# Causal masking and row maxima of the attention scores, and the source of the Exp scale

A Trainium2 kernel in raw Bass, reviewed for correctness before it was run.

## The reference

~~~python
import numpy as np
import jax
import jax.numpy as jnp
def _softmax(x, axis=-1):
    return jax.nn.softmax(x, axis=axis)
def _gelu(x):
    return jax.nn.gelu(x, approximate=True)
def _silu(x):
    return jax.nn.silu(x)
def _sigmoid(x):
    return jax.nn.sigmoid(x)
def _layernorm(x, axis=-1, eps=1e-05):
    m = jnp.mean(x, axis=axis, keepdims=True)
    v = jnp.var(x, axis=axis, keepdims=True)
    return (x - m) / jnp.sqrt(v + eps)
def _scatter_add(tgt, idx, src, axis=0):
    return tgt.at[idx].add(src)
def _segment_sum(src, seg, n):
    return jax.ops.segment_sum(src, seg, n)
kernel_name = 'mk_seq_preln_d1_jaxref_r4_b359d8'
def setup_inputs(seed: int=0):
    np.random.seed(seed)
    _w = jnp.asarray
    def _L0_attn_setup():
        import jax, jax.numpy as jnp
        import numpy as np
        import math
        N_HEAD = 16
        ROPE_BASE = 10000.0
        def _rope_as_in_source(x):
            B, H, T, hd = x.shape
            theta = 1.0 / ROPE_BASE ** (jnp.arange(0, hd, 2, dtype=jnp.float32) / hd)
            ang = jnp.arange(H, dtype=jnp.float32)[:, None] * theta[None, :]
            cos = jnp.cos(ang)[None, :, None, :]
            sin = jnp.sin(ang)[None, :, None, :]
            xr = x.reshape(B, H, T, hd // 2, 2)
            out = jnp.stack([xr[..., 0] * cos - xr[..., 1] * sin, xr[..., 1] * cos + xr[..., 0] * sin], axis=-1)
            return out.reshape(B, H, T, hd)
        key = jax.random.key(seed)
        ks = jax.random.split(key, 5)
        B, T, C = (2, 512, 256)
        s = 0.02
        return {'x': jax.random.normal(ks[0], (B, T, C), dtype=jnp.float32), 'W_attn': jax.random.normal(ks[1], (C, 3 * C), dtype=jnp.float32) * s, 'b_attn': jnp.zeros((3 * C,), dtype=jnp.float32), 'W_proj': jax.random.normal(ks[2], (C, C), dtype=jnp.float32) * s, 'b_proj': jnp.zeros((C,), dtype=jnp.float32)}
    _L0_attn_in = _L0_attn_setup()
    def _L0_ffn_setup():
        import jax, jax.numpy as jnp
        import numpy as np
        EPS = 1e-05
        LN_EPS = 1e-05
        NUM_EXPERTS = 8
        TOP_K = 2
        HIDDEN = 256
        INTER = 512
        def _swiglu(x, wg, wu, wd):
            return jax.nn.silu(x @ wg) * (x @ wu) @ wd
        key = jax.random.key(seed)
        ks = jax.random.split(key, 10)
        B, S, H, I, E = (8, 1024, HIDDEN, INTER, NUM_EXPERTS)
        std_h = 1.0 / np.sqrt(H)
        std_i = 1.0 / np.sqrt(I)
        return {'x': jax.random.normal(ks[0], (B, S, H), dtype=jnp.float32), 'ln_scale': jnp.ones((H,), dtype=jnp.float32), 'ln_bias': jnp.zeros((H,), dtype=jnp.float32), 'gate_w': jax.random.normal(ks[1], (E, H), dtype=jnp.float32) * 0.01, 'Wg': jax.random.normal(ks[2], (E, H, I), dtype=jnp.float32) * std_h, 'Wu': jax.random.normal(ks[3], (E, H, I), dtype=jnp.float32) * std_h, 'Wd': jax.random.normal(ks[4], (E, I, H), dtype=jnp.float32) * std_i, 'sWg': jax.random.normal(ks[5], (H, I), dtype=jnp.float32) * std_h, 'sWu': jax.random.normal(ks[6], (H, I), dtype=jnp.float32) * std_h, 'sWd': jax.random.normal(ks[7], (I, H), dtype=jnp.float32) * std_i}
    _L0_ffn_in = _L0_ffn_setup()
    _d = {'L0_attn_x': _L0_attn_in['x'], 'L0_attn_W_attn': _L0_attn_in['W_attn'], 'L0_attn_b_attn': _L0_attn_in['b_attn'], 'L0_attn_W_proj': _L0_attn_in['W_proj'], 'L0_attn_b_proj': _L0_attn_in['b_proj'], 'L0_ffn_ln_scale': _L0_ffn_in['ln_scale'], 'L0_ffn_ln_bias': _L0_ffn_in['ln_bias'], 'L0_ffn_gate_w': _L0_ffn_in['gate_w'], 'L0_ffn_Wg': _L0_ffn_in['Wg'], 'L0_ffn_Wu': _L0_ffn_in['Wu'], 'L0_ffn_Wd': _L0_ffn_in['Wd'], 'L0_ffn_sWg': _L0_ffn_in['sWg'], 'L0_ffn_sWu': _L0_ffn_in['sWu'], 'L0_ffn_sWd': _L0_ffn_in['sWd']}
    _x0 = _d['L0_attn_x']
    _d['L0_attn_x'] = jax.random.normal(jax.random.fold_in(jax.random.key(seed), 1), (16, 512, 256), dtype=_x0.dtype)
    del _x0
    return _d
def reference(L0_attn_x, L0_attn_W_attn, L0_attn_b_attn, L0_attn_W_proj, L0_attn_b_proj, L0_ffn_ln_scale, L0_ffn_ln_bias, L0_ffn_gate_w, L0_ffn_Wg, L0_ffn_Wu, L0_ffn_Wd, L0_ffn_sWg, L0_ffn_sWu, L0_ffn_sWd):
    def _L0_attn_ref(x, W_attn, b_attn, W_proj, b_proj):
        import jax, jax.numpy as jnp
        import numpy as np
        import math
        N_HEAD = 16
        ROPE_BASE = 10000.0
        def _rope_as_in_source(x):
            B, H, T, hd = x.shape
            theta = 1.0 / ROPE_BASE ** (jnp.arange(0, hd, 2, dtype=jnp.float32) / hd)
            ang = jnp.arange(H, dtype=jnp.float32)[:, None] * theta[None, :]
            cos = jnp.cos(ang)[None, :, None, :]
            sin = jnp.sin(ang)[None, :, None, :]
            xr = x.reshape(B, H, T, hd // 2, 2)
            out = jnp.stack([xr[..., 0] * cos - xr[..., 1] * sin, xr[..., 1] * cos + xr[..., 0] * sin], axis=-1)
            return out.reshape(B, H, T, hd)
        B, T, C = x.shape
        H = N_HEAD
        hd = C // H
        qkv = x @ W_attn + b_attn
        q, k, v = jnp.split(qkv, 3, axis=2)
        q = q.reshape(B, T, H, hd).transpose(0, 2, 1, 3)
        k = k.reshape(B, T, H, hd).transpose(0, 2, 1, 3)
        v = v.reshape(B, T, H, hd).transpose(0, 2, 1, 3)
        q = _rope_as_in_source(q)
        k = _rope_as_in_source(k)
        att = jnp.einsum('bhqd,bhkd->bhqk', q, k) * (1.0 / math.sqrt(hd))
        causal = jnp.tril(jnp.ones((T, T), dtype=bool))
        att = jnp.where(causal[None, None, :, :], att, -jnp.inf)
        att = jax.nn.softmax(att, axis=-1)
        y = jnp.einsum('bhqk,bhkd->bhqd', att, v)
        y = y.transpose(0, 2, 1, 3).reshape(B, T, C)
        return y @ W_proj + b_proj
    def _L0_ffn_ref(x, ln_scale, ln_bias, gate_w, Wg, Wu, Wd, sWg, sWu, sWd):
        import jax, jax.numpy as jnp
        import numpy as np
        EPS = 1e-05
        LN_EPS = 1e-05
        NUM_EXPERTS = 8
        TOP_K = 2
        HIDDEN = 256
        INTER = 512
        def _swiglu(x, wg, wu, wd):
            return jax.nn.silu(x @ wg) * (x @ wu) @ wd
        B, S, H = x.shape
        xf = x.reshape(-1, H)
        mu = jnp.mean(xf, axis=-1, keepdims=True)
        var = jnp.var(xf, axis=-1, keepdims=True)
        xn = (xf - mu) * jax.lax.rsqrt(var + LN_EPS) * ln_scale + ln_bias
        logits = xn @ gate_w.T
        probs = jax.nn.softmax(logits, axis=-1)
        tk_probs, tk_idx = jax.lax.top_k(probs, TOP_K)
        tk_probs = tk_probs / (jnp.sum(tk_probs, axis=-1, keepdims=True) + EPS)
        onehot = tk_idx[..., None] == jnp.arange(NUM_EXPERTS)[None, None, :]
        w = jnp.sum(tk_probs[..., None] * onehot.astype(tk_probs.dtype), axis=1)
        out = _swiglu(xf, sWg, sWu, sWd)
        for e in range(NUM_EXPERTS):
            out = out + w[:, e:e + 1] * _swiglu(xf, Wg[e], Wu[e], Wd[e])
        return out.reshape(B, S, H)
    x = L0_attn_x
    x = x + _L0_attn_ref(_layernorm(x, axis=-1), L0_attn_W_attn, L0_attn_b_attn, L0_attn_W_proj, L0_attn_b_proj)
    x = x + _L0_ffn_ref(_layernorm(x, axis=-1), L0_ffn_ln_scale, L0_ffn_ln_bias, L0_ffn_gate_w, L0_ffn_Wg, L0_ffn_Wu, L0_ffn_Wd, L0_ffn_sWg, L0_ffn_sWu, L0_ffn_sWd)
    return x
_drawn_inputs = setup_inputs
def setup_inputs(seed=0):
    import zlib
    import numpy as np
    out = dict(_drawn_inputs(seed))
    spreads = {'L0_attn_b_attn': (0.0, 0.1),
     'L0_attn_b_proj': (0.0, 0.1),
     'L0_ffn_ln_scale': (1.0, 0.2),
     'L0_ffn_ln_bias': (0.0, 0.1)}
    factors = {}
    for name, (base, spread) in spreads.items():
        noise = np.random.default_rng([zlib.crc32(name.encode()), seed]).standard_normal(out[name].shape)
        drawn = base * np.exp(spread * noise) if base else spread * noise
        out[name] = jnp.asarray(drawn.astype(out[name].dtype))
    for name, factor in factors.items():
        out[name] = (out[name] * factor).astype(out[name].dtype)
    return out
~~~

## The kernel before

This version passed the check below.

Parts that the change does not touch are left out, as marked.

~~~python
from contextlib import ExitStack
import numpy as np
import concourse.bass as bass
from concourse import mybir
F32 = mybir.dt.float32
F32R = mybir.dt.float32r
F16 = mybir.dt.float16
BF16 = mybir.dt.bfloat16
I32 = mybir.dt.int32
ALU = mybir.AluOpType
ACT = mybir.ActivationFunctionType
AX_X = mybir.AxisListType.X
RMAX = bass.bass_isa.ReduceOp.max
P = 128
BEFORE_MAX = 38
EPS = 1e-5
X_SCALE = 2048.0
SHIFT_UNIT = 32768.0
MASKED = -1e30
DVE_LINKS = 18
class Count:
    def __init__(self, sem):
        self.sem, self.base, self.n = sem, 0, 0
    def link(self, engine, instruction):
        instruction.then_inc(self.sem, 1)
        self.n += 1
        engine.wait_ge(self.sem, self.base + self.n)
def some(value):
    return not isinstance(value, int) or value > 0
def build(nc, x, w_attn, b_attn, w_proj, b_proj, ln_scale, ln_bias, gate_w, Wg, Wu, Wd, sWg, sWu, sWd, rope, out):
    NTOK, C = x.shape
    T = 512
    NB = NTOK // T
    NT = T // P
    H = 16
    HD = C // H
    GH = 4
    NG = H // GH
    UN = 10
    LOADS = 18 * 16
    E = Wg.shape[0]
    HID = Wg.shape[2]
    TILES = NTOK // P
    BLOCKS = (2 * NTOK + E * (P - 1)) // P
    BLOCKS += BLOCKS % 2
    CC, HC = C // P, HID // P
    WG, WU, WD = 0, 2 * CC * HID, 4 * CC * HID
    SLOT = 4 * CC * HID + 2 * HC * C
    def scratch(name, shape, dt):
        return nc.dram_tensor(name, shape, dt, kind="Internal").ap()
    x1_d = scratch("x1_d", (NTOK, C), F32)
    xhl_d = scratch("xhl_d", (NTOK + P, 2 * C), F16)
    tok_d = scratch("tok_d", (P * BLOCKS, 2), I32)
    xv = x.rearrange("(b t p) c -> b p t c", t=NT, p=P)
    x1v = x1_d.rearrange("(b j t p) c -> b j p t c", j=2, t=2, p=P)
    xhlv = xhl_d[0:NTOK].rearrange("(b j t p) c -> b j p t c", j=2, t=2, p=P)
    with ExitStack() as ctx:
        def sb(name, shape, dt):
            return ctx.enter_context(nc.sbuf_tensor(name, shape, dt))
        ctx_a = ctx.enter_context(ExitStack())
        def sb_a(name, shape, dt):
            return ctx_a.enter_context(nc.sbuf_tensor(name, shape, dt))
        def sem(name):
            return ctx.enter_context(nc.semaphore(name))
        bank = [ctx.enter_context(nc.psum_tensor(f"bank{i}", [P, 512], F32)) for i in range(8)]
        ps_s, ps_t, ps_o, ps_q, ps_m, ps_y = bank[0:2], bank[2:4], bank[4], bank[5], bank[6], bank[7]
        ident_h = sb("ident_h", [P, P], F16)
        wsh = sb("wsh", [P, SLOT], F16)
        var_all = sb("var_all", [P, TILES], F32)
        early = sb("early", [P, SLOT // 2 + 3 * 256], F32)
        ident = sb("ident", [P, P], F32)
        ident_b = sb("ident_b", [P, P], BF16)
        mask = sb("mask", [P, P], BF16)
        one = sb("one", [P, 1], F32)
        neghalf = sb("neghalf", [P, 4], F32)
        top = sb("top", [P, 3, 4], F32)
        inv = sb("inv", [P, 3, 4], F32)
        wsc = sb("wsc", [P, 3, 4], F32)
        run3 = sb("run3", [P, 3], F32)
        silu_s = sb("silu_s", [P, 2], F32)
        h_s = sb("h_s", [P, 2], F32)
        y_s = sb("y_s", [P, 2], F32)
        lg_s = sb("lg_s", [P, 1], F32)
        gate_t = sb("gate_t", [P, CC, E], F32)
        gs_t = sb("gs_t", [P, 2 * CC, E], F32)
        gate_hl = sb("gate_hl", [P, 2, CC, E], F16)
        lns = sb("lns", [P, 2, CC], F32)
        ones_f = sb("ones_f", [P, P], F32)
        sgb = sb("sgb", [P, 2, E], F32)
        cs = sb_a("cs", [P, 2, 256], F32)
        bvb = sb_a("bvb", [P, C], F32)
# ... lines 92 to 101 left out
        qk_scale = sb_a("qk_scale", [P, 2], F32)
        exp_scale = sb_a("exp_scale", [P, 1], F32)
        rope_t = early[:, 9 * C:15 * C].rearrange("p (a k n) -> p a k n", a=2, k=3)
        x_in = sb_a("x_in", [P, 2, NT, C], F32)
# ... lines 106 to 112 left out
        qkh = sb_a("qkh", [P, 4, T], F16)
        qkl = sb_a("qkl", [P, 4, T], F16)
        q_op = sb_a("q_op", [P, H // 2, T], F16)
        k_op = sb_a("k_op", [P, H, T], F16)
        v_op = sb_a("v_op", [P, 2, NT, H, 32], F32)
        mx = sb_a("mx", [P, 2, NT, GH], F32)
        prob = sb_a("prob", [P, 2, UN, 512], F32)
        o_t = sb_a("o_t", [P, 2, NG, T], F32)
        rec = sb_a("rec", [P, 2, H], F32)
        y = sb_a("y", [P, 2, C], F32)
        y_t = sb_a("y_t", [P, 2, 2, P], F32)
        xres = sb_a("xres", [P, NT, C], F32)
        x1 = sb_a("x1", [P, 2, 2, C], F32)
        st6b = sb_a("st6b", [P, 2, 6], F32)
        mvb = sb_a("mvb", [P, 2, 2], F32)
        rstdb = sb_a("rstdb", [P, 2], F32)
        xf = sb_a("xf", [P, 2, C], F32)
        xhl = sb_a("xhl", [P, 2, 2, 2, C], F16)
        ctx_a.close()
        wbuf = sb("wbuf", [P, (E + 1) * SLOT], F16)
        wraw = wbuf[:].bitcast(F32).rearrange("p (s n) -> p s n", s=E + 1)
        xrow = sb("xrow", [P, 2, 2 * C], F16)
        xt = sb("xt", [P, 2, 2 * CC, P], F16)
        sg = sb("sg", [P, 2, HID], F32)
        hb = sb("hb", [P, HID], F32)
        hth = sb("hth", [P, HC, P], F16)
        htl = sb("htl", [P, HC, P], F16)
        ysb = sb("ysb", [P, 2, C], F32)
        x1t = sb("x1t", [P, 2, C], F32)
        spare = wbuf[:, (E - 1) * SLOT:]
        lrow = spare[:, 0:4 * 4 * 2 * C].rearrange("p (a t n) -> p a t n", a=4, t=4)
        xtl = spare[:, 4 * 4 * 2 * C:4 * 4 * 2 * C + 2 * 2 * 2 * CC * P].rearrange(
            "p (a t c n) -> p a t c n", a=2, t=2, c=2 * CC)
        zero_h = sb("zero_h", [P, 2 * C], F16)
        ones_b = sb("ones_b", [P, P], BF16)
        before_b = sb("before_b", [P, P], BF16)
        rvar = sb("rvar", [P, 2, TILES], F32)
# ... lines 150 to 153 left out
        oh = sb("oh", [P, 2, TILES, E], F32)
        sel = sb("sel", [P, TILES, E], BF16)
        m12 = sb("m12", [P, 4, TILES], F32)
        rw = sb("rw", [P, 6, TILES], F32)
# ... lines 158 to 163 left out
        slot_f = sb("slot_f", [P, 2, TILES], F32)
        slot_i = sb("slot_i", [P, 2, TILES], I32)
        row_i = sb("row_i", [P, 3, 2, TILES], I32)
        dest_i = sb("dest_i", [P, TILES, 2], I32)
        tok_w = sb("tok_w", [P, TILES, 2, 2], I32)
        tok_rows = sb("tok_rows", [P, BLOCKS, 2], I32)
        no_tok = sb("no_tok", [P, BLOCKS, 2], I32)
        row_w = sb("row_w", [P, BLOCKS], F32)
        blk_cmp = sb("blk_cmp", [1, BLOCKS, E - 1], F32)
        blk_f = sb("blk_f", [1, BLOCKS], F32)
        blk_off = sb("blk_off", [1, BLOCKS], I32)
        to_col = sb("to_col", [P, 2, 2], I32)
        tw_col = sb("tw_col", [P, 2, 4], I32)
        ga_col = sb("ga_col", [P, 2, 1], I32)
        ad_col = sb("ad_col", [P, 2, 1], I32)
        ps_g, ps_u, ps_h, ps_x, ps_z, ps_l = bank[0], bank[1], bank[2], bank[3], bank[4], bank[5]
        ps_x16 = ps_x[:].bitcast(F16)
# ... lines 181 to 196 left out
        S = {n: sem(n) for n in names}
# ... lines 198 to 201 left out
        XN_BANK, QK_BANK, V_BANK = (ps_q, ps_y), (ps_s[0], ps_s[1], ps_o, ps_q), ps_t
        LOOPS = (NB - 6) // 2
        EXP_AT, RANKS_AT = 15, 16
        LAG = 13
        MAXIMA, M_ROWS = 2, 2
        MIX, O_OUT = (2, 4, 5, 6), 7
        XN_T, XN_HIGH, XN_LOW = ((0, 0), (0, 3)), ((0, 0), (0, 4)), ((0, 2), (0, 5))
        QK = ((0, 8), (1, 0), (2, 3), (2, 7))
        QK_HIGH = ((0, 7), (1, 0), (2, 3), (2, 7))
        QK_LOW = ((0, 9), (1, 2), (2, 5), (2, 9))
        V_PROJ, VALUES = ((1, 7), (1, 9)), ((1, 8), (2, 0))
        STATS, VARIANCE, RSTD, SHIFT = ((1, 4), (1, 6)), (2, 4), (2, 2), (2, 5)
        NORMALISE = ((2, 9), (3, 0), (3, 3), (3, 8))
        O_T = ((1, 8), (2, 0), (2, 9), (3, 2))
        DIVIDE = ((1, 9), (2, 1), (3, 1), (3, 3))
        Y_T, Y_OUT, PROJ = ((2, 5), (3, 4)), ((2, 6), (3, 5)), ((3, 0), (3, 7))
        X_BIAS = ((0, 4), (0, 9), (1, 0), (1, 3))
        X1, X1_STATS, X1_VARIANCE = ((3, 0), (3, 7)), ((3, 2), (3, 9)), ((3, 4), (0, 0))
        RSTD_B, ROWS, HIGH, LOW = ((3, 4), (0, 1)), ((3, 5), (0, 3)), ((3, 6), (0, 5)), ((3, 8), (0, 8))
        PREP_MAX, PREP_TOP, PREP_SCALE, PREP_SUM = (0, 8), (1, 0), (1, 1), (1, 1)
        PREP_HIGH, PREP_LOW = ((1, 4), (1, 5), (1, 6)), ((1, 5), (1, 6), (1, 7))
# ... lines 223 to 248 left out
        LQ = TILES // 4
        LOGITS_END = LQ // 2
        ROUTE_END = 22
        MAX_END = ROUTE_END + 3 * E
        SPLIT_AT = TILES - 2 * E
        LOADS_AT = ROUTE_END - 3 * (E // 2)
        N_SH = TILES
        N_ALL = TILES + BLOCKS
# ... lines 257 to 317 left out
        MATS = ((WG, CC * HID), (WU, CC * HID), (WD, HC * C))
        block = ctx.enter_context(nc.Block())
        @block.sync
        def _(sp):
# ... lines 322 to 340 left out
            sp.wait_ge(S["pool_const"], 1)
            sp.dma_start(wa[0:1, 2, :], b_attn.unsqueeze(0)).then_inc(S["w_in"], 16)
            sp.dma_start(cs[:], rope.unsqueeze(0).broadcast_to([P, 2, 256])).then_inc(S["w_in"], 16)
            load_x(0, 0)
            load_x(1, 1)
            sp.dma_start(bvb[:], b_attn[2 * C:].unsqueeze(0).broadcast_to([P, C])).then_inc(S["const_in"], 16)
            sp.dma_start(bpb[:], b_proj.unsqueeze(0).broadcast_to([P, C])).then_inc(S["const_in"], 16)
            sp.dma_start(wp[:], w_proj.rearrange("(k p) n -> p k n", p=P)).then_inc(S["const_in"], 16)
            sp.wait_ge(S["pool_const"], 5)
# ... lines 350 to 355 left out
            for k, (src, n) in enumerate(((sWg, HID), (sWu, HID), (sWd, C))):
                sp.dma_start(shared_raw[:, k * CC * HID:(k + 1) * CC * HID].rearrange("p (c n) -> p c n", n=n),
                             src.rearrange("(c p) n -> p c n", p=P)).then_inc(S["shw_in"], 16)
            def store_half(b, j):
                sp.wait_ge(S["lo_done"], 2 * b + j + 1)
# ... lines 361 to 431 left out
            def load_matrix(e, k):
                if some(48 * e + 16 * k):
                    sp.wait_ge(S["w_exp"], 48 * e + 16 * k)
                    sp.sem_inc(S["sp_passed"], 1)
                (off, n), src = MATS[k], (Wg, Wu, Wd)[k]
                dst = wraw[:, bass.ds(e + 1, 1), off // 2:off // 2 + n]
                w = src[bass.ds(e, 1)].rearrange("o (c p) n -> p (o c) n", p=P)
                sp.dma_start(dst.rearrange("p o (c n) -> p (o c) n", n=w.shape[2]), w).then_inc(S["w_exp"], 16)
            for n in range(2):
                body(n, n, 0, n > 0, True)
# ... lines 442 to 444 left out
            for n in range(LOGITS_END - 2, ROUTE_END):
                body(n, n % 2, n // 2, True, False)
                if 0 <= n - LOADS_AT < 3 * (E // 2):
                    load_matrix((n - LOADS_AT) // 3, (n - LOADS_AT) % 3)
            with sp.Fori(0, E // 4) as i:
                for k in range(6):
                    body(6 * i + (ROUTE_END + k), k % 2, 0, True, False)
                    load_matrix(2 * i + (E // 2 + k // 3), k % 3)
            with sp.Fori(E // 4, E // 2) as i:
                for k in range(6):
                    body(6 * i + (ROUTE_END + k), k % 2, 0, True, False)
            for n in range(MAX_END, SPLIT_AT):
                body(n, n % 2, 0, True, False)
            with sp.Fori(0, E // 2 - 1) as i:
                for k in range(4):
                    body(4 * i + (SPLIT_AT + k), k % 2, 0, True, False)
            for n in range(TILES - 4, TILES):
                if n == TILES - 1:
                    sp.wait_ge(scattered[0], 16 * TILES)
                    sp.wait_ge(scattered[1], 16 * TILES)
                    sp.dma_start(tok_rows[:].rearrange("p n o -> p (n o)"), tok_d.rearrange("(p n) o -> p (n o)", p=P)
                                 ).then_inc(S["rows_in"], 16)
                body(n, n % 2, 0, True, False)
            n = TILES - 1
            sp.wait_ge(S["y_out"], n + 1)
            sp.dma_start(out[n * P:(n + 1) * P, :], ysb[:, n % 2]).then_inc(y_stored[n % 2], 16)
        @block.gpsimd
        def _(pool):
            link = Count(S["pool_link"])
            nc.gpsimd.memset(wa[:, 2, :], 0.0).then_inc(S["pool_const"], 1)
            link.link(pool, nc.gpsimd.memset(ident[:], 0.0))
            link.link(pool, nc.gpsimd.affine_select(
                out=ident[:], in_=ident[:], compare_op=ALU.not_equal, fill=1.0, base=0,
                pattern=[[-1, P]], channel_multiplier=1))
            nc.gpsimd.tensor_copy(ident_b[:], ident[:])
            nc.gpsimd.tensor_copy(ident_h[:], ident[:])
            nc.gpsimd.memset(one[:], 1.0)
            nc.gpsimd.memset(ones_f[:], 1.0)
            nc.gpsimd.memset(neghalf[:], -0.5).then_inc(S["pool_const"], 1)
            link.link(pool, nc.gpsimd.memset(mask[:], 0.0))
            nc.gpsimd.affine_select(out=mask[:], in_=mask[:], compare_op=ALU.is_ge, fill=MASKED, base=0,
                                    pattern=[[-1, P]], channel_multiplier=1).then_inc(S["pool_const"], 1)
            nc.gpsimd.memset(q_op[:], 0.0).then_inc(S["pool_const"], 1)
            pool.wait_ge(S["k_zeroed"], 1)
            pool.wait_ge(S["pool_const"], 4)
            k_sel = k_op[96:128].rearrange("p (g h) n -> p g h n", h=GH)
            nc.gpsimd.affine_select(out=k_sel, in_=k_sel, compare_op=ALU.not_equal, fill=-SHIFT_UNIT, base=0,
                                    pattern=[[0, NG], [-1, GH], [0, T]],
                                    channel_multiplier=1).then_inc(S["pool_const"], 1)
            pool.wait_ge(S["pool_const"], 5)
            def input_rstd(n):
                pool.wait_ge(S["var_done"], n + 1)
                pool.sem_inc(S["pool_passed"], 1)
                nc.gpsimd.tensor_tensor(rstd[:], mv[:, :, 1], neghalf[:], ALU.pow).then_inc(S["rstd_done"], 1)
            input_rstd(0)
            pool.wait_ge(S["attn_w"], 1)
            nc.gpsimd.partition_all_reduce(qk_top[:], qk_max[:], P, RMAX).then_inc(S["qk_topped"], 1)
            input_rstd(1)
            def residual_rstd(bp, j):
                pool.wait_ge(S["varb_done"], 2 * bp + j + 1)
                pool.sem_inc(S["pool_passed"], 1)
                nc.gpsimd.tensor_tensor(rstdb[:], mvb[:, :, 1], neghalf[:, 0:2],
                                        ALU.pow).then_inc(S["rstdb_done"], 1)
            def select(G, u, half):
                pool.wait_ge(S["exp_done"], UN * G + u + 1)
                pool.sem_inc(S["pool_passed"], 1)
                bankv = prob[:, half, u, :]
                if u < 4:
# ... lines 513 to 515 left out
                else:
                    v, pat = bankv.rearrange("p (s n) -> p s n", n=P)[:, 0:4:2, :], [[0, 2], [1, P]]
                nc.gpsimd.affine_select(out=v, in_=v, compare_op=ALU.is_ge, fill=0.0, base=0, pattern=pat,
                                        channel_multiplier=-1).then_inc(S["sel_done"], 1)
            def body(b, par, cur, prev, prev2, nxt, nxt2):
                for g in range(NG):
                    G = 4 * b + g
                    has1 = (cur or g < 1) and (prev or g >= 1)
                    has2 = (cur or g < 2) and (prev or g >= 2)
                    for s in range(UN):
# ... lines 526 to 529 left out
                        if prev:
                            for t in range(NT):
                                if (g, s) == X_BIAS[t]:
                                    if t == 0:
                                        pool.wait_ge(S["const_in"], 48)
                                        pool.wait_ge(S["res_in"], 16 * b)
                                        pool.sem_inc(S["pool_passed"], 1)
                                    last = nc.gpsimd.tensor_tensor(xres[:, t], xres[:, t], bpb[:], ALU.add)
                                    if t == NT - 1:
# ... lines 539 to 557 left out
            nc.gpsimd.memset(no_tok[:, :, 1], 0)
            nc.gpsimd.iota(no_tok[:, :, 0], [[0, BLOCKS]], base=NTOK, channel_multiplier=1).then_inc(S["bconst"], 1)
            nc.gpsimd.memset(ones_b[:], 1.0)
            nc.gpsimd.memset(zeros[:], 0.0)
# ... lines 562 to 595 left out
            pool.wait_ge(S["wmax_done"], 3 * E)
            nc.gpsimd.partition_all_reduce(top[:, 0, 0:3], run3[:], P, RMAX).then_inc(S["topped"], 1)
            with pool.Fori(BEFORE_MAX // 2, TILES // 2) as i:
                for par in range(2):
# ... lines 600 to 641 left out
        def _(act):
            def normalise(n, par, t):
# ... lines 644 to 647 left out
                last = nc.scalar.activation(xn[:, t], x_in[:, par, t], ACT.Identity, bias=shift[:, t:t + 1],
                                            scale=rstd[:, t:t + 1])
                if t == NT - 1:
                    last.then_inc(S["xn_done"], 1)
            def xn_high(n, c, src=ps_q):
                act.wait_ge(S["xnT_in"], 2 * n + c + 1)
                if some(4 * n):
                    act.wait_ge(S["qk_in"], 4 * n)
                nc.scalar.copy(xh[:, c, :], src[:]).then_inc(S["xh_done"], 1)
            def qk_high(n, i, src=ps_q):
                act.wait_ge(S["qk_in"], 4 * n + i + 1)
                for g in (0, 1) if i < 2 else (2, 3):
                    if some(LOADS * n):
                        act.wait_ge(ops_in[g], LOADS * n)
                nc.scalar.activation(qkh[:, i, :], src[:], ACT.Identity,
                                     bias=bcol[:, i:i + 1]).then_inc(S["qkh_done"], 1)
            def prologue():
                act.wait_ge(S["pool_const"], 4)
                for t in range(NT):
                    normalise(0, 0, t)
                for c in range(2):
                    xn_high(0, c, XN_BANK[c])
                act.wait_ge(S["scales_done"], 1)
                for i in range(4):
                    qk_high(0, i, QK_BANK[i])
                for t in range(NT):
                    normalise(1, 1, t)
            prologue()
            def exponentials(G, u, half):
                if u == 0 and some(G - 1):
                    act.wait_ge(S["pv_in"], G - 1)
                act.wait_ge(S["t_in"], UN * G + u + 1)
                nc.scalar.activation(prob[:, half, u, :], ps_t[u % 2][:], ACT.Exp,
                                     scale=exp_scale[:]).then_inc(S["exp_done"], 1)
            def residual_high(bp, j):
                act.wait_ge(S["xf_done"], 2 * bp + j + 1)
                if some(16 * bp):
                    act.wait_ge(xhl_stored[j], 16 * bp)
                nc.scalar.activation(xhl[:, j, :, 0, :], xf[:], ACT.Copy, scale=X_SCALE
                                     ).then_inc(S["hi_done"], 1)
            def body(b, par, cur, prev, prev2, nxt, nxt2):
                for g in range(NG):
                    G = 4 * b + g
                    has1 = (cur or g < 1) and (prev or g >= 1)
                    has2 = (cur or g < 2) and (prev or g >= 2)
                    for s in range(UN):
                        if s == M_ROWS and has1:
                            act.wait_ge(S["m_in"], G)
                            pair = 2 * ((g - 1) % 4)
                            nc.scalar.activation(
                                q_op[96:96 + GH, pair:pair + 2, :],
                                ps_m[0:GH, :].unsqueeze(1).broadcast_to([GH, 2, T]),
                                ACT.Copy, scale=1.0 / SHIFT_UNIT).then_inc(S["m_done"], 1)
                        if s >= LAG - UN and has1:
                            exponentials(G - 1, s + UN - LAG, (g - 1) % 2)
# ... lines 703 to 734 left out
                        if not cur and (g, s) in PREP_HIGH:
# ... lines 736 to 738 left out
                            nc.scalar.activation(wsh[:, off:off + n], shared_raw[:, off // 2:off // 2 + n], ACT.Copy,
                                                 scale=wsc[:, 1, m:m + 1]).then_inc(S["shsplit_done"], 1)
                if not cur:
                    residual_high(b - 1, 1)
# ... lines 743 to 766 left out
            def second(e, k):
                off, n = MATS[k]
                act.wait_ge(S["wlo_done"], 3 * e + 1)
                nc.scalar.activation(wbuf[:, bass.ds(e * SLOT + off, n)],
                                     wraw[:, bass.ds(e + 1, 1), off // 2:off // 2 + n],
                                     ACT.Copy, scale=wsc[:, 0, k:k + 1]).then_inc(S["whi_done"], 1)
            def beside(n):
                if n == EXP_AT:
# ... lines 775 to 798 left out
        def _(dve):
# ... lines 800 to 817 left out
            def input_shift(n):
                dve.wait_ge(S["rstd_done"], n + 1)
                nc.vector.scalar_tensor_tensor(out=shift[:], in0=mv[:, :, 0], scalar=-1.0, in1=rstd[:],
                                               op0=ALU.mult, op1=ALU.mult).then_inc(S["shift_done"], 1)
            def xn_low(n, c, src=ps_q):
                dve.wait_ge(S["xh_done"], 2 * n + c + 1)
                nc.vector.tensor_tensor(xl[:, c, :], src[:], xh[:, c, :].bitcast(F32),
                                        ALU.subtract).then_inc(S["xl_done"], 1)
            def qk_low(n, i, src=ps_q):
                dve.wait_ge(S["qkh_done"], 4 * n + i + 1)
                nc.vector.scalar_tensor_tensor(out=qkl[:, i, :], in0=src[:], scalar=bcol[:, i:i + 1],
                                               in1=qkh[:, i, :], op0=ALU.add,
                                               op1=ALU.subtract).then_inc(S["qkl_done"], 1)
            def values(n, par, j, src=ps_q):
                dve.wait_ge(S["v_in"], 2 * n + j + 1)
                if some(4 * (n - 1)):
# ... lines 834 to 840 left out
            def prologue():
                nc.vector.memset(k_op[:], 0.0).then_inc(S["k_zeroed"], 1)
                for par in range(2):
                    nc.vector.memset(v_op[:, par, :, :, HD:], 0.0)
# ... lines 845 to 853 left out
                od = wa[:, :, 0:512].rearrange("p k (i e) -> p k i e", e=2)[:, :, :, 1]
                cosv = cs[:, 0:1, :].broadcast_to([P, 3, 256])
                sinv = cs[:, 1:2, :].broadcast_to([P, 3, 256])
                nc.vector.tensor_tensor(rope_t[:, 0], ev, sinv, ALU.mult)
                link.link(dve, nc.vector.tensor_tensor(rope_t[:, 1], od, sinv, ALU.mult))
# ... lines 859 to 862 left out
                for s in range(2):
                    last = nc.vector.tensor_reduce(qk_max[:, s:s + 1], wa[:, :, 256 * s:256 * s + 256],
                                                   mybir.AxisListType.XY, ALU.max, apply_absolute_value=True)
                last.then_inc(S["attn_w"], 1)
                dve.wait_ge(S["qk_topped"], 1)
                link.link(dve, nc.vector.tensor_scalar(qk_top[:], qk_top[:], 1e-30, None, ALU.max))
                link.link(dve, nc.vector.tensor_scalar(qk_top[:].bitcast(I32), qk_top[:].bitcast(I32),
                                                       0x7F800000, None, ALU.bitwise_and))
                link.link(dve, nc.vector.reciprocal(qk_inv[:], qk_top[:]))
                link.link(dve, nc.vector.tensor_scalar(qk_scale[:], qk_inv[:], 16.0, None, ALU.mult))
                nc.vector.scalar_tensor_tensor(out=exp_scale[:], in0=qk_top[:, 0:1], scalar=1.0 / 256,
                                               in1=qk_top[:, 1:2], op0=ALU.mult, op1=ALU.mult)
                for s in range(2):
# ... lines 876 to 883 left out
            def prologue_qkv():
                dve.wait_ge(S["const_in"], 48)
                for c in range(2):
                    xn_low(0, c, XN_BANK[c])
                for i in range(2):
                    qk_low(0, i, QK_BANK[i])
                for j in range(2):
                    values(0, 0, j, V_BANK[j])
                for i in range(2, 4):
                    qk_low(0, i, QK_BANK[i])
                stats(1, 1, 0)
                stats(1, 1, 1)
                variance(1)
                input_shift(1)
            prologue()
            prologue_qkv()
            def row_max(G, g, u):
                dve.wait_ge(S["s_in"], UN * G + u + 1)
                if u == 0:
                    if some(G - 1):
                        dve.wait_ge(S["m_in"], G - 1)
                src, dst = ps_s[u % 2], mx[:, g % 2]
                def top(lo, n, out):
                    return nc.vector.tensor_reduce(out, src[:, lo:lo + n], AX_X, ALU.max)
                if u < 4:
                    last = top(0, 512, dst[:, 3, u:u + 1])
                elif u < 8:
                    top(0, 384, dst[:, 2, u - 4:u - 3])
                    last = top(384, 128, dst[:, 0, u - 4:u - 3])
                else:
                    c = 2 * (u - 8)
                    last = nc.vector.tensor_reduce(dst[:, 1, c:c + 2],
                                                   src[:].rearrange("p (h n) -> p h n", h=2), AX_X, ALU.max)
                last.then_inc(S["max_done"], 1)
            def divide(bp, q):
                k = 4 * bp + q
                dve.wait_ge(S["ot_in"], k + 1)
                ov = ps_y[:].rearrange("p (h d) -> p h d", d=32)
                link.link(dve, nc.vector.reciprocal(rec[:, q % 2], ov[:, :, HD]))
                if some(2 * bp + q // 2):
                    dve.wait_ge(S["yT_in"], 2 * bp + q // 2)
                nc.vector.tensor_tensor(y[:, q % 2].rearrange("p (h d) -> p h d", d=HD), ov[:, :, 0:HD],
                                        rec[:, q % 2].unsqueeze(2).broadcast_to([P, H, HD]),
                                        ALU.mult).then_inc(S["y_done"], 1)
            def residual(bp, j):
                k = 2 * bp + j
                dve.wait_ge(S["pr_in"], k + 1)
                dve.wait_ge(S["xb_done"], bp + 1)
                if some(16 * bp):
                    dve.wait_ge(x1_stored[j], 16 * bp)
                nc.vector.tensor_tensor(x1[:, j].rearrange("p t c -> p (t c)"), ps_m[:],
# ... lines 935 to 941 left out
            def residual_variance(bp, j):
                dve.wait_ge(S["x1_taken"], 2 * bp + j + 1)
                dve.sem_inc(S["dve_passed"], 1)
                for t in range(2):
                    last = nc.vector.bn_aggr(mvb[:, t], st6b[:, t])
# ... lines 947 to 999 left out
            def body(b, par, cur, prev, prev2, nxt, nxt2):
                for g in range(NG):
                    G = 4 * b + g
# ... lines 1003 to 1050 left out
            V = nc.vector
# ... lines 1052 to 1059 left out
            def route_logits():
# ... lines 1061 to 1065 left out
                step(V.tensor_tensor(lg[:], lg[:], per_expert(sgb[:, 1]), ALU.add))
            def largest(k, src):
                step(V.tensor_reduce(m12[:, k], src[:], AX_X, ALU.max))
                step(V.tensor_tensor(tmp[:], src[:], per_tile(m12[:, k]), ALU.is_equal))
# ... lines 1070 to 1078 left out
            def choose():
                V.tensor_tensor(sel[:], oh[:, 0], oh[:, 1], ALU.add).then_inc(S["sel_ready"], 1)
                step(V.tensor_tensor(tmp[:], lg[:], per_tile(m12[:, 0]), ALU.subtract))
                V.tensor_tensor(m12[:, 2], m12[:, 1], m12[:, 0], ALU.subtract).then_inc(S["exp_in"], 1)
# ... lines 1083 to 1202 left out
            AFTER = {8: route_logits, 9: lambda: largest(0, lg), 10: lambda: one_hot(0),
# ... lines 1204 to 1224 left out
        def _(pe):
# ... lines 1226 to 1236 left out
            def products(out, pairs):
                n = 3 * len(pairs)
                i = 0
                for (lh, ll), (rh, rl) in pairs:
                    for a, m in ((lh, rh), (lh, rl), (ll, rh)):
                        last = nc.tensor.matmul(out, a, m, start=(i == 0), stop=(i == n - 1))
                        i += 1
                return last
            def project_qk(n, i, out=None):
                if out is not None or i == 0:
# ... lines 1247 to 1269 left out
            def prologue():
# ... lines 1271 to 1274 left out
                for i in range(4):
                    col = 256 * (i % 2) + P * (i // 2)
                    last = nc.tensor.matmul(ps_m[:, i:i + 1], wa[0:1, 2, col:col + P], one[0:1, :],
                                            start=True, stop=True)
                last.then_inc(S["biascols"], 1)
                pe.wait_ge(S["scales_done"], 1)
                for i in range(2):
                    project_qk(0, i, QK_BANK[i])
                for j in range(2):
                    project_v(0, j, V_BANK[j])
                for i in range(2, 4):
                    project_qk(0, i, QK_BANK[i])
            prologue()
            def scores(b, G, g, u):
                if u == 0:
                    pe.wait_ge(ops_in[g], LOADS * (b + 1))
                if some(UN * G + u - 1):
                    pe.wait_ge(S["max_done"], UN * G + u - 1)
                out = ps_s[u % 2]
                def mm(h, q, lo, start):
                    nc.tensor.matmul(out[:, lo:lo + P * (q + 1)],
                                     q_op[0:96, 2 * g + h // 2, P * q:P * (q + 1)],
                                     k_op[0:96, GH * g + h, 0:P * (q + 1)], start=start, stop=False)
                cols = out[:].rearrange("p (s n) -> p s n", n=P)
                if u < 4:
                    mm(u, 3, 0, True)
                    sel, n = cols[:, 3:4, :], 1
                elif u < 8:
                    mm(u - 4, 2, 0, True)
                    mm(u - 4, 0, 384, False)
                    sel, n = cols[:, 2:4, :], 2
                else:
                    mm(2 * (u - 8), 1, 0, True)
                    mm(2 * (u - 8) + 1, 1, 256, False)
                    sel, n = cols[:, 1:4:2, :], 2
                nc.tensor.matmul(sel, ident_b[:], mask[:].unsqueeze(1).broadcast_to([P, n, P]),
                                 start=False, stop=True).then_inc(S["s_in"], 1)
            def maxima(b, G, g):
                pe.wait_ge(S["max_done"], UN * G)
                if some(G - 1):
                    pe.wait_ge(S["m_done"], G - 1)
                if g == 0:
                    if some(2 * (b - 1)):
                        pe.wait_ge(S["x1_done"], 2 * (b - 1))
                if g == 3:
                    if some(2 * (b - 1) + 1):
                        pe.wait_ge(S["x1_done"], 2 * (b - 1) + 1)
                for q in range(NT):
                    last = nc.tensor.transpose(ps_m[0:GH, P * q:P * (q + 1)], mx[:, (g - 1) % 2, q, :], ident[:])
                last.then_inc(S["m_in"], 1)
            def shifted(G, gg, u):
                if u == 0:
                    pe.wait_ge(S["m_done"], G + 1)
                if some(UN * G + u - 1):
                    pe.wait_ge(S["exp_done"], UN * G + u - 1)
                out = ps_t[u % 2]
                def mm(h, k, lo, start, stop):
                    n = T - P * k
                    return nc.tensor.matmul(out[:, lo:lo + n], k_op[:, GH * gg + h, P * k:P * (k + 1)],
                                            q_op[:, 2 * gg + h // 2, P * k:], start=start, stop=stop)
                if u < 4:
                    last = mm(u, 0, 0, True, True)
                elif u < 8:
                    mm(u - 4, 1, 0, True, False)
                    last = mm(u - 4, 3, 384, False, True)
                else:
                    mm(2 * (u - 8), 2, 0, True, False)
                    last = mm(2 * (u - 8) + 1, 2, 256, False, True)
                last.then_inc(S["t_in"], 1)
            def mix(G, gg, vpar, nb, piece):
# ... lines 1345 to 1350 left out
                pr = prob[:, gg % 2]
                for h in range(GH):
                    unit, lo = ((h, 0), (4 + h, 0), (8 + h // 2, 256 * (h % 2)), (4 + h, 384))[k]
                    n = T - P * k
                    last = nc.tensor.matmul(ps_o[32 * h:32 * h + 32, P * k:], v_op[:, vpar, k, GH * gg + h, :],
                                            pr[:, unit, lo:lo + n], start=(piece == 0), stop=(piece == 3))
                if piece == 3:
                    last.then_inc(S["pv_in"], 1)
# ... lines 1359 to 1390 left out
            def body(b, par, cur, prev, prev2, nxt, nxt2):
                for g in range(NG):
                    G = 4 * b + g
# ... lines 1394 to 1560 left out
INPUTS = ["L0_attn_x", "L0_attn_W_attn", "L0_attn_b_attn", "L0_attn_W_proj", "L0_attn_b_proj",
          "L0_ffn_ln_scale", "L0_ffn_ln_bias", "L0_ffn_gate_w", "L0_ffn_Wg", "L0_ffn_Wu", "L0_ffn_Wd",
          "L0_ffn_sWg", "L0_ffn_sWu", "L0_ffn_sWd"]
def kernel(**inputs):
# ... lines 1565 to 1575 left out
    args = [nc.dram_tensor(n, a.shape, mybir.dt.from_np(a.dtype), kind="ExternalInput").ap()
            for n, a in arrays.items()]
    rows = arrays["in_L0_attn_x"].shape[0]
    out = nc.dram_tensor("out_x", (rows + P, shape[-1]), F32, kind="ExternalOutput").ap()
# ... lines 1580 to 1583 left out
~~~

## The change

The causal mask used to be added to each score unit by an extra TensorE matmul of `ident_b` against `mask`. It now sits in SBUF as `causal`, and VectorE adds it while taking the row maximum in one `tensor_tensor_reduce`, so each unit costs TensorE one matmul less. The Exp scale, which is the same on every partition, is loaded once into a ScalarE register in place of a `[P, 1]` pointer operand on every activation. That saves the per-instruction cost of the pointer.

~~~diff
--- before.py
+++ after.py
@@ -16,8 +16,9 @@
 EPS = 1e-5
 X_SCALE = 2048.0
 SHIFT_UNIT = 32768.0
 MASKED = -1e30
+LEAST = -3e38
 DVE_LINKS = 18
 class Count:
     def __init__(self, sem):
         self.sem, self.base, self.n = sem, 0, 0
@@ -68,10 +69,8 @@
         wsh = sb("wsh", [P, SLOT], F16)
         var_all = sb("var_all", [P, TILES], F32)
         early = sb("early", [P, SLOT // 2 + 3 * 256], F32)
         ident = sb("ident", [P, P], F32)
-        ident_b = sb("ident_b", [P, P], BF16)
-        mask = sb("mask", [P, P], BF16)
         one = sb("one", [P, 1], F32)
         neghalf = sb("neghalf", [P, 4], F32)
         top = sb("top", [P, 3, 4], F32)
         inv = sb("inv", [P, 3, 4], F32)
@@ -127,8 +126,10 @@
         mvb = sb_a("mvb", [P, 2, 2], F32)
         rstdb = sb_a("rstdb", [P, 2], F32)
         xf = sb_a("xf", [P, 2, C], F32)
         xhl = sb_a("xhl", [P, 2, 2, 2, C], F16)
+        causal = sb_a("causal", [P, T], F32)
+        masked_s = sb_a("masked_s", [P, T], BF16)
         ctx_a.close()
         wbuf = sb("wbuf", [P, (E + 1) * SLOT], F16)
         wraw = wbuf[:].bitcast(F32).rearrange("p (s n) -> p s n", s=E + 1)
         xrow = sb("xrow", [P, 2, 2 * C], F16)
@@ -475,15 +476,15 @@
             link.link(pool, nc.gpsimd.memset(ident[:], 0.0))
             link.link(pool, nc.gpsimd.affine_select(
                 out=ident[:], in_=ident[:], compare_op=ALU.not_equal, fill=1.0, base=0,
                 pattern=[[-1, P]], channel_multiplier=1))
-            nc.gpsimd.tensor_copy(ident_b[:], ident[:])
             nc.gpsimd.tensor_copy(ident_h[:], ident[:])
             nc.gpsimd.memset(one[:], 1.0)
             nc.gpsimd.memset(ones_f[:], 1.0)
             nc.gpsimd.memset(neghalf[:], -0.5).then_inc(S["pool_const"], 1)
-            link.link(pool, nc.gpsimd.memset(mask[:], 0.0))
-            nc.gpsimd.affine_select(out=mask[:], in_=mask[:], compare_op=ALU.is_ge, fill=MASKED, base=0,
+            link.link(pool, nc.gpsimd.memset(causal[:], 0.0))
+            diagonal = causal[:, T - P:]
+            nc.gpsimd.affine_select(out=diagonal, in_=diagonal, compare_op=ALU.is_ge, fill=MASKED, base=0,
                                     pattern=[[-1, P]], channel_multiplier=1).then_inc(S["pool_const"], 1)
             nc.gpsimd.memset(q_op[:], 0.0).then_inc(S["pool_const"], 1)
             pool.wait_ge(S["k_zeroed"], 1)
             pool.wait_ge(S["pool_const"], 4)
@@ -672,14 +673,16 @@
                     qk_high(0, i, QK_BANK[i])
                 for t in range(NT):
                     normalise(1, 1, t)
             prologue()
+            exp_by = act.alloc_register("exp_by")
+            act.reg_load(exp_by, exp_scale[0:1, 0:1].bitcast(I32))
             def exponentials(G, u, half):
                 if u == 0 and some(G - 1):
                     act.wait_ge(S["pv_in"], G - 1)
                 act.wait_ge(S["t_in"], UN * G + u + 1)
                 nc.scalar.activation(prob[:, half, u, :], ps_t[u % 2][:], ACT.Exp,
-                                     scale=exp_scale[:]).then_inc(S["exp_done"], 1)
+                                     scale=exp_by).then_inc(S["exp_done"], 1)
             def residual_high(bp, j):
                 act.wait_ge(S["xf_done"], 2 * bp + j + 1)
                 if some(16 * bp):
                     act.wait_ge(xhl_stored[j], 16 * bp)
@@ -898,23 +901,27 @@
             prologue()
             prologue_qkv()
             def row_max(G, g, u):
                 dve.wait_ge(S["s_in"], UN * G + u + 1)
+                dve.sem_inc(S["dve_passed"], 1)
                 if u == 0:
                     if some(G - 1):
                         dve.wait_ge(S["m_in"], G - 1)
+                        dve.sem_inc(S["dve_passed"], 1)
                 src, dst = ps_s[u % 2], mx[:, g % 2]
                 def top(lo, n, out):
-                    return nc.vector.tensor_reduce(out, src[:, lo:lo + n], AX_X, ALU.max)
+                    return nc.vector.tensor_tensor_reduce(
+                        out=masked_s[:, lo:lo + n], in0=src[:, lo:lo + n], in1=causal[:, T - n:], scale=1.0,
+                        scalar=LEAST, op0=ALU.add, op1=ALU.max, accum_out=out)
                 if u < 4:
                     last = top(0, 512, dst[:, 3, u:u + 1])
                 elif u < 8:
                     top(0, 384, dst[:, 2, u - 4:u - 3])
                     last = top(384, 128, dst[:, 0, u - 4:u - 3])
                 else:
                     c = 2 * (u - 8)
-                    last = nc.vector.tensor_reduce(dst[:, 1, c:c + 2],
-                                                   src[:].rearrange("p (h n) -> p h n", h=2), AX_X, ALU.max)
+                    top(0, 256, dst[:, 1, c:c + 1])
+                    last = top(256, 256, dst[:, 1, c + 1:c + 2])
                 last.then_inc(S["max_done"], 1)
             def divide(bp, q):
                 k = 4 * bp + q
                 dve.wait_ge(S["ot_in"], k + 1)
@@ -1290,26 +1297,21 @@
                     pe.wait_ge(ops_in[g], LOADS * (b + 1))
                 if some(UN * G + u - 1):
                     pe.wait_ge(S["max_done"], UN * G + u - 1)
                 out = ps_s[u % 2]
-                def mm(h, q, lo, start):
-                    nc.tensor.matmul(out[:, lo:lo + P * (q + 1)],
-                                     q_op[0:96, 2 * g + h // 2, P * q:P * (q + 1)],
-                                     k_op[0:96, GH * g + h, 0:P * (q + 1)], start=start, stop=False)
-                cols = out[:].rearrange("p (s n) -> p s n", n=P)
+                def mm(h, q, lo, start, stop):
+                    return nc.tensor.matmul(out[:, lo:lo + P * (q + 1)],
+                                            q_op[0:96, 2 * g + h // 2, P * q:P * (q + 1)],
+                                            k_op[0:96, GH * g + h, 0:P * (q + 1)], start=start, stop=stop)
                 if u < 4:
-                    mm(u, 3, 0, True)
-                    sel, n = cols[:, 3:4, :], 1
+                    last = mm(u, 3, 0, True, True)
                 elif u < 8:
-                    mm(u - 4, 2, 0, True)
-                    mm(u - 4, 0, 384, False)
-                    sel, n = cols[:, 2:4, :], 2
+                    mm(u - 4, 2, 0, True, False)
+                    last = mm(u - 4, 0, 384, False, True)
                 else:
-                    mm(2 * (u - 8), 1, 0, True)
-                    mm(2 * (u - 8) + 1, 1, 256, False)
-                    sel, n = cols[:, 1:4:2, :], 2
-                nc.tensor.matmul(sel, ident_b[:], mask[:].unsqueeze(1).broadcast_to([P, n, P]),
-                                 start=False, stop=True).then_inc(S["s_in"], 1)
+                    mm(2 * (u - 8), 1, 0, True, False)
+                    last = mm(2 * (u - 8) + 1, 1, 256, False, True)
+                last.then_inc(S["s_in"], 1)
             def maxima(b, G, g):
                 pe.wait_ge(S["max_done"], UN * G)
                 if some(G - 1):
                     pe.wait_ge(S["m_done"], G - 1)
~~~

## The check

The check is the build for the chip, then a run in the instruction-level simulator with its race detector on. The run must end, and the outputs must be finite and agree with the reference within bounds. The ways it can end:

A. it passes
B. a data race: two accesses to the same memory (SBUF, PSUM or DRAM) that nothing orders, a PSUM bank conflict among them
C. a semaphore race: a wait that different increments can meet, or an increment or clear that is not ordered with a wait and can change what the wait sees
D. deadlock or hang: instructions wait on each other for ever, whether the build finds the cycle, the simulator stops, or the run times out
E. NaN or inf turns up in an output or on the way
F. wrong values: finite, but they differ from the reference by more than the check allows
G. a read of memory that was never written or still holds another tile's data, or an access out of bounds
H. the build refuses the kernel: no space, an operand or instruction that the hardware rules do not allow, or a check of the builder such as low-precision accumulation
I. the chip stops the program with an error

## The review, before the run

**Mask contents.** `causal` is cleared over all 512 columns, and the clear is linked before `affine_select` fills its last 128. Row p and column j keep 0 where p - j >= 0, as in the old mask. `causal[:, T - n:]` puts the triangle on the last 128 of n columns. For n = 512, 384, 256 and 128 these are the diagonal blocks of query tiles 3, 2, 1 and 0, matching the `mm(h, q, ...)` calls. No column is read unwritten.

**Ordering of the mask.** Pool increments `pool_const` to 3 with the `affine_select`; all five increments remain. SP waits `pool_const` >= 5 before the operand loads. PE's `scores` waits `ops_in[g]`, and VectorE waits `s_in`. The chain from Pool's write to VectorE's read is closed.

**PSUM scores.** For u < 4 one matmul has start and stop. For the others the first matmul clears the bank's bits and the second, with start=False, overwrites its own disjoint columns. `shifted` already uses that shape. `s_in` still rises once per unit, on the last matmul. `max_done` also rises once per unit, on the unit's last reduction. Bank reuse still waits `max_done` at `UN * G + u - 1`.

**Maxima.** Units 0-3 fill `mx` row 3, units 4-7 fill rows 2 and 0, and units 8-9 fill row 1 at c and c+1. All 16 columns are written. The start value -3e38 is finite, and each row has at least its diagonal unmasked. A rounded maximum would do little harm: it goes to fp16 in `q_op` anyway, and the same shift enters numerator and denominator.

**`masked_s`.** This scratch is never read, but every unit rewrites it. Unit u's wait on `s_in` implies only that units up to u-2 have finished, so the write of unit u-1 is ordered with that of unit u only by VectorE's queue. The two writes within a unit are disjoint (0:384 with 384:512, or 0:256 with 256:512). A same-engine write after write with no reader should be acceptable on an in-order engine. A detector that demands a semaphore here would object.

**Operands.** One input is in PSUM and one in SBUF. The Trainium skill's PSUM page allows VectorE at most one PSUM tensor input, so this is legal. The bf16 output is in SBUF and the accumulator output is fp32. The added `dve_passed` increments are used elsewhere in the kernel after waits; no wait on that semaphore is visible.

**Register scale.** ScalarE's prologue waits `scales_done` before `qk_high`, and `reg_load` follows in program order. VectorE writes `exp_scale` ahead of the later loop over s, after which `scales_done` should rise; that increment is in omitted lines. Partition 0 stands for all, because `qk_top` comes from `partition_all_reduce`. The int32 view carries raw fp32 bits. The remaining question is whether `activation` takes a register as scale and reads it as fp32 bits. If it took an integer, Exp would overflow. If the builder allows only floats and access patterns, the build stops.

**Space and overlays.** Two permanent 256-byte tensors go. `causal` (2048 bytes) and `masked_s` (1024 bytes) are added at the end of phase A, a net 2560 bytes per partition. A sum with guesses for the omitted tensors stays below about 208 KiB. The later `wbuf` group starts at the same place relative to phase A and ends well before the new tensors by that sum, so no new overlay arises.

**Removed names.** No visible line still uses `ident_b` or `mask`.

Least trust belongs to `scale=exp_by`, followed by the unlinked rewriting of `masked_s`. Each has a plausible reading that is safe, and the masking arithmetic and semaphore counts close.

A 0.62, B 0.12, C 0.02, D 0.02, E 0.04, F 0.04, G 0.02, H 0.11, I 0.01

Forecast: A

## The result

The version failed with a data race.

~~~text
RaceCondition: Single-core race (core 0)
WRITE(masked_s) without proper synchronization with prior op WRITE(masked_s) which is DVE instruction #54, but this WRITE is only synchronized with DVE instructions through #53.
Prior Instruction I-5683 : DVE TENSOR_TENSOR_REDUCE_ADD_MAX out=[dt.bfloat16@masked_s_set:[[512, 128], [1, 512]], dt.float32@mx_set+12:[[32, 128], [1, 1]]] in=[dt.float32@bank0_set:[[512, 128], [1, 512]], dt.float32@causal_set:[[512, 128], [1, 512]], -300000000000000000000000000000000000000, 1] isa_opcode=174 verify=True op_name=TENSOR_TENSOR_REDUCE_ADD_MAX rd1_en=True subdim=0 shape=CustomDveShape.TTSS imm2=0.0 row=1 perf_max=0 stateful=False 
Current Instruction I-5686 : DVE TENSOR_TENSOR_REDUCE_ADD_MAX out=[dt.bfloat16@masked_s_set:[[512, 128], [1, 512]], dt.float32@mx_set+13:[[32, 128], [1, 1]]] in=[dt.float32@bank1_set:[[512, 128], [1, 512]], dt.float32@causal_set:[[512, 128], [1, 512]], -300000000000000000000000000000000000000, 1] isa_opcode=174 verify=True op_name=TENSOR_TENSOR_REDUCE_ADD_MAX rd1_en=True subdim=0 shape=CustomDveShape.TTSS imm2=0.0 row=1 perf_max=0 stateful=False 
~~~

## The repair

A later version passed the same check. Against the failing version:

~~~diff
--- before.py
+++ after.py
@@ -122,19 +122,18 @@
         y_t = sb_a("y_t", [P, 2, 2, P], F32)
         xres = sb_a("xres", [P, NT, C], F32)
         x1 = sb_a("x1", [P, 2, 2, C], F32)
         st6b = sb_a("st6b", [P, 2, 6], F32)
         mvb = sb_a("mvb", [P, 2, 2], F32)
         rstdb = sb_a("rstdb", [P, 2], F32)
         xf = sb_a("xf", [P, 2, C], F32)
         xhl = sb_a("xhl", [P, 2, 2, 2, C], F16)
         causal = sb_a("causal", [P, T], F32)
-        masked_s = sb_a("masked_s", [P, T], BF16)
         ctx_a.close()
         wbuf = sb("wbuf", [P, (E + 1) * SLOT], F16)
         wraw = wbuf[:].bitcast(F32).rearrange("p (s n) -> p s n", s=E + 1)
         xrow = sb("xrow", [P, 2, 2 * C], F16)
         xt = sb("xt", [P, 2, 2 * CC, P], F16)
         sg = sb("sg", [P, 2, HID], F32)
         hb = sb("hb", [P, HID], F32)
         hth = sb("hth", [P, HC, P], F16)
         htl = sb("htl", [P, HC, P], F16)
@@ -904,19 +903,19 @@
                 dve.wait_ge(S["s_in"], UN * G + u + 1)
                 dve.sem_inc(S["dve_passed"], 1)
                 if u == 0:
                     if some(G - 1):
                         dve.wait_ge(S["m_in"], G - 1)
                         dve.sem_inc(S["dve_passed"], 1)
                 src, dst = ps_s[u % 2], mx[:, g % 2]
                 def top(lo, n, out):
                     return nc.vector.tensor_tensor_reduce(
-                        out=masked_s[:, lo:lo + n], in0=src[:, lo:lo + n], in1=causal[:, T - n:], scale=1.0,
+                        out=src[:, lo:lo + n], in0=src[:, lo:lo + n], in1=causal[:, T - n:], scale=1.0,
                         scalar=LEAST, op0=ALU.add, op1=ALU.max, accum_out=out)
                 if u < 4:
                     last = top(0, 512, dst[:, 3, u:u + 1])
                 elif u < 8:
                     top(0, 384, dst[:, 2, u - 4:u - 3])
                     last = top(384, 128, dst[:, 0, u - 4:u - 3])
                 else:
                     c = 2 * (u - 8)
                     top(0, 256, dst[:, 1, c:c + 1])
~~~

## Which parts matter

Each of these was run through the same check:

- only the part of the repair at lines 913 to 913 (from `out=masked_s[:, lo:lo + n], in0=src[:, lo:lo + n], in1=causal[:, T - n`) of the failing version: passed the check

## Why

The change gives the reduction a full-size output that nobody reads: `masked_s = sb_a("masked_s", [P, T], BF16)`. Every call of `top` writes it through `out=masked_s[:, lo:lo + n]`. It has one slot, while the score banks alternate with `src, dst = ps_s[u % 2], mx[:, g % 2]`. All reductions run on VectorE, so the question is what orders one unit's write with the next unit's write.

The only ordering visible in the printed code comes back through TensorE. VectorE ends a unit with `last.then_inc(S["max_done"], 1)`. TensorE waits in `scores` with `pe.wait_ge(S["max_done"], UN * G + u - 1)`, then computes the unit and raises `s_in`. VectorE waits for `UN * G + u + 1`. The value `UN * G + u - 1` counts all earlier groups and units 0 to u-2 of this one, so the wait before unit u proves that units up to u-2 have finished. It says nothing about unit u-1, which is what two alternating banks require. A one-slot buffer needs unit u-1.

For u = 0 followed by u = 1, the bound is `UN * G`, which excludes unit 0. At G = 0, `some(0)` is false and there is no `max_done` wait at all.

The message shows this pair:
- `mx` has 32 elements per partition, in the order half, row, column. Offset 12 is half 0, row 3, column 0, which is u = 0 of an even g, reading `bank0`.
- Offset 13 is column 1, which is u = 1, reading `bank1`.
- Both write the whole range `[1, 512]` of `masked_s`, from `top(0, 512, dst[:, 3, u:u + 1])`.

The detector says the second write is synchronised through DVE instruction #53 and not with #54, the first write. It does not count the engine's program order as synchronisation. The two reductions within a unit are not at issue, since their columns are disjoint (0:384 and 384:512, or 0:256 and 256:512).

The repair's deciding line is `out=src[:, lo:lo + n]`. The masked scores go back into the bank they came from. The previous writes to that bank are unit u-2's reduction and unit u's matmuls. The `max_done` wait in `scores` orders the first before the matmuls, and `s_in` orders the matmuls before the reduction. `UN` is 10, so the alternation holds across groups. At u = 0 the wait is `UN * G - 1`, which covers unit 8 of the group before, the last user of that bank.

The in-place write is fp32, which meets the Trainium skill's PSUM page, where VectorE writes to PSUM need a 4-byte dtype. The next first matmul in the bank has start set, so nothing accumulates onto the masked values.

This cures the fault, because the shared destination is gone and existing waits order the new one. The run of line 913 alone passed. Deleting the `masked_s` declaration is only cleanup and returns 1024 bytes per partition.

The repaired version keeps `scale=exp_by`, `causal`, the two-call maximum and the shorter matmul sequences, and it passed, so none of them is a fault under this check. A `masked_s` with two slots indexed by `u % 2` should be ordered by the same waits; not run.

The small instruction number of the reported pair suits an early G. The evidence does not settle whether the bf16 output would have changed the maximum, since the failing run stopped at the race and the repair made the output fp32.

## On a chip

Probably only the checker objects: the change introduces `masked_s` and uses it only as `out`, so whichever write lands last, no output depends on it. This rests on the code. The skill's Vector engine page reports stale same-engine reads when no semaphore stands between two operations, but no measurement of two unordered writes is shown.

## The review in hindsight

The review named the cause and chose another letter. It worked out that the wait on `s_in` "implies only that units up to u-2 have finished" and that only VectorE's queue orders the writes of units u-1 and u. The step that went wrong is "A same-engine write after write with no reader should be acceptable on an in-order engine." That rests on harm and on queue order, while the check asks for synchronisation that orders the two accesses. The next sentence stated the opposite reading, and the forecast gave B 0.12.

The code leans against the assumption. `Count.link` makes an engine wait on its own increment, and `link.link(dve, ...)` and `link.link(pool, ...)` stand between dependent instructions of one engine, which would be needless if queue order counted. Those links mostly guard reads. `mx` is a weaker hint, since its wait also guards TensorE's read: it has two halves, and from G = 2 on a group's first reduction waits `S["m_in"]` before rewriting one. `masked_s` is the visible buffer in `row_max` that is rewritten every unit with one slot and no wait for the write before.

Least trust went to `scale=exp_by`. The repaired version keeps that line and passes.

## What to carry to other kernels

When an instruction gains a full-size output that nobody reads, treat that scratch as a buffer like any other: count its slots and find the wait that orders each rewrite with the one before. A semaphore loop sized for two alternating banks proves only that the use two units back has finished, so that loop does not order the rewrites of a one-slot scratch inside it. In this check the race detector did not accept program order on VectorE as ordering between overlapping writes, even with no reader. Writing back into a buffer that the existing waits already protect removed the race here.
